# Decoder layer: selective scan, cross-attention and expert feed-forward over 32 sequences

A Trainium2 kernel in Tile, and a series of changes to it. Each change is traced through the code, then its result is given.

For each of 32 sequences the kernel runs a gated selective-scan mixer, a cross-attention block, and a feed-forward in which each of eight experts serves one block of positions. The work is written as Python generators, and `in_order` interleaves their steps on a modelled `Clock`, so the order of the code is the order in which the steps are chosen. Matmul results other than the scan's `b_bc` go to one-bank PSUM tiles of tag `mm`. `take`, `more` and `done` count these banks, while `ps_bu` holds the scan's inputs in banks of its own. SBUF pools of one to six buffers carry data from stage to stage, and records such as `us`, `gated` and `stored` hold a chain back until another chain has written its part.

## The inputs

The reference program's inputs, by name, type and shape:

~~~text
x: float32 [32, 256, 256]
ctx_1024: float32 [32, 256, 256]
L0_attn_W_in: float32 [1024, 256]
L0_attn_b_in: float32 [1024]
L0_attn_conv_w: float32 [512, 1, 3]
L0_attn_conv_b: float32 [512]
L0_attn_W_x: float32 [96, 512]
L0_attn_W_dt: float32 [512, 64]
L0_attn_b_dt: float32 [512]
L0_attn_A_log: float32 [512, 16]
L0_attn_W_out: float32 [256, 512]
L0_attn_b_out: float32 [256]
L0_xattn_w_q: float32 [256, 256]
L0_xattn_b_q: float32 [256]
L0_xattn_w_k: float32 [256, 256]
L0_xattn_b_k: float32 [256]
L0_xattn_w_v: float32 [256, 256]
L0_xattn_b_v: float32 [256]
L0_xattn_w_o: float32 [256, 256]
L0_xattn_b_o: float32 [256]
L0_ffn_w1: float32 [8, 256, 704]
L0_ffn_w3: float32 [8, 256, 704]
L0_ffn_w2: float32 [8, 704, 256]
~~~

## The kernel

This version passes the check below.

~~~python
from contextlib import ExitStack
import concourse.bass as bass
import concourse.tile as tile
from concourse import mybir
from concourse.masks import make_identity
from concourse._compat import with_exitstack
F32 = mybir.dt.float32
AF = mybir.ActivationFunctionType
ALU = mybir.AluOpType
AX = mybir.AxisListType
PSUM = bass.MemoryType.PSUM
DRAM = bass.MemoryType.DRAM
P = 128
B, L, D = 32, 256, 256
DI, NS, DTR = 512, 16, 64
NDC = DI // P
CHUNK = 64
NL = 8
DL = 16
NQ = NS // NL
GB = 2
STRIP = DL * GB
NBLK = DI // STRIP
NJ = P // STRIP
STEPS = B * NBLK
AHEAD = 3
HBUFS = 6
RING = 6
H, DK = 16, 16
NG = 4
XP = DTR + 1 + 2 * NS
E, FF = 8, 704
NFC = 6
CT = L // E
LANDING = 4.5
PATIENCE = 15.0
MARGIN = 0.5
EPS = 1e-5
class Clock:
    def __init__(self):
        self.at = {"PE": 0.0, "ACT": 0.0, "DVE": 0.0, "POOL": 0.0, "SP": 0.0}
        self.base = 0.0
        self.now = 0.0
    def spend(self, engine, us, after=0.0):
        self.at[engine] = max(self.at[engine], after, self.base) + us
        return self.at[engine] + 0.3
class Chain:
    def __init__(self, gen, lag):
        self.gen, self.lag, self.over = gen, lag, False
        self.ready, self.engine = 0.0, "SP"
    def time(self):
        t = self.ready() if callable(self.ready) else self.ready
        return t if t is None or self.engine != "DVE" else t + MARGIN
    def step(self, clock, base):
        clock.base = base
        try:
            self.ready, self.engine = next(self.gen)
        except StopIteration:
            self.over = True
def in_order(clock, chains):
    while True:
        live = [(c, c.time()) for c in chains if not c.over]
        if not live:
            return
        able = [(max(t, clock.at[c.engine]), t + c.lag, n, c) for n, (c, t) in enumerate(live)
                if t is not None]
        assert able, "no chain can go on"
        first = min(able)
        rivals = [x for x in able if x[3].engine == first[3].engine and x[0] <= first[0] + 0.15]
        start, _, _, c = min(rivals, key=lambda x: x[1:3])
        clock.now = max(clock.now, start)
        c.step(clock, start)
@with_exitstack
def decoder_kernel(ctx: ExitStack, tc: tile.TileContext, a: dict, out: bass.AP):
    nc = tc.nc
    clock = Clock()
    spend = clock.spend
    cpool = ctx.enter_context(tc.tile_pool(name="const", bufs=1))
    dram = ctx.enter_context(tc.tile_pool(name="dram", bufs=1, space=DRAM))
    ident = cpool.tile([P, P], F32, name="ident")
    make_identity(nc, ident)
    power = cpool.tile([P, 2, 1], F32, name="power")
    nc.gpsimd.memset(power, -0.5)
    x2d = dram.tile([B, L, D], F32, name="x2d")
    ph = ctx
    ph.enter_context(tc.manual_schedule())
    wp = ph.enter_context(tc.tile_pool(name="w", bufs=1))
    keep = ph.enter_context(tc.tile_pool(name="keep", bufs=1))
    unit1 = ph.enter_context(tc.tile_pool(name="unit1", bufs=1))
    unit2 = ph.enter_context(tc.tile_pool(name="unit2", bufs=2))
    unit3 = ph.enter_context(tc.tile_pool(name="unit3", bufs=3))
    esp = ph.enter_context(tc.tile_pool(name="esp", bufs=4))
    ldp = ph.enter_context(tc.tile_pool(name="ldp", bufs=AHEAD + 1))
    hp = ph.enter_context(tc.tile_pool(name="hp", bufs=HBUFS))
    small = ph.enter_context(tc.tile_pool(name="small", bufs=4))
    bcd = ph.enter_context(tc.tile_pool(name="bcd", bufs=2, space=DRAM))
    ps_bu = ph.enter_context(tc.tile_pool(name="ps_bu", bufs=1, space=PSUM))
    ps_mm = ph.enter_context(tc.tile_pool(name="ps_mm", bufs=RING, space=PSUM))
    xs, x1s, cts = {}, {}, {}
    def load_x(b):
        xs[b] = unit2.tile([P, 2, D], F32, tag="x", name=f"x_{b}")
        nc.sync.dma_start(xs[b], a["x"][b].rearrange("(t p) d -> p t d", p=P))
        xs_at[b] = clock.now + LANDING
    def load_x1(b):
        x1s[b] = unit2.tile([P, 2, D], F32, tag="x1", name=f"x1_{b}")
        nc.sync.dma_start(x1s[b], a["x"][b].rearrange("(t p) d -> p t d", p=P))
    def load_ctx(b):
        cts[b] = unit1.tile([P, 2, L], F32, tag="ctxT", name=f"ctxT_{b}")
        nc.sync.dma_start(cts[b], a["ctxT"][b].rearrange("(k p) t -> p k t", p=P))
    def weight(name, rows, cols):
        t = wp.tile([P, rows // P, cols], F32, name=name)
        nc.sync.dma_start(t, a[name].rearrange("(k p) c -> p k c", p=P))
        return t
    def column(name, cols):
        t = wp.tile([P, cols], F32, name=name)
        nc.sync.dma_start(t, a[name])
        return t
    def row(name):
        t = wp.tile([P, D], F32, name=name)
        nc.sync.dma_start(t, a[name].partition_broadcast(P))
        return t
    def heads(n):
        w = wp.tile([P, 2, D], F32, name="w_" + n)
        src = a["w_" + n].rearrange("(k p) (h c) -> p k h c", p=P, c=32)
        for k in range(2):
            dst = w[:, k].rearrange("p (h c) -> p h c", c=DK)
            nc.sync.dma_start(dst, src[:, k, :, :DK])
        bias = wp.tile([P, 2], F32, name="b_" + n)
        for h in range(H):
            r = DK * (h % 8)
            j = 32 * (h % 4)
            src = a["b_" + n][j : j + DK, h // 4 : h // 4 + 1]
            nc.sync.dma_start(bias[r : r + DK, h // 8 : h // 8 + 1], src)
        return w, bias
    w_in = weight("w_in", D, 2 * DI)
    b_in = column("b_in", 2 * NDC)
    conv_w = column("conv_w", NDC * 3)
    conv_b = column("conv_b", NDC)
    w_x = wp.tile([P, NDC, XP], F32, name="w_x")
    nc.gpsimd.memset(w_x[:, :, DTR : DTR + 1], 0.0)
    src = a["w_x"].rearrange("(k p) c -> p k c", p=P)
    nc.sync.dma_start(w_x[:, :, :DTR], src[:, :, :DTR])
    nc.sync.dma_start(w_x[:, :, DTR + 1 :], src[:, :, DTR:])
    w_dt = wp.tile([DTR + 1, DI], F32, name="w_dt")
    nc.sync.dma_start(w_dt[:DTR], a["w_dt"])
    for c in range(NDC):
        src = a["b_dt"][:, c : c + 1].rearrange("p o -> o p")
        nc.sync.dma_start(w_dt[DTR:, c * P : (c + 1) * P], src)
    one = wp.tile([P, 1], F32, name="one")
    nc.gpsimd.memset(one, 0.0)
    nc.gpsimd.memset(one[DTR : DTR + 1], 1.0)
    a_neg = wp.tile([P, NJ, GB, NDC * NQ], F32, name="a_neg")
    src = a["a_log"].rearrange("(j r g) (k n) -> j g k r n", r=DL, g=GB, n=NL)
    for k in range(NDC * NQ):
        for j in range(NJ):
            for g in range(GB):
                nc.sync.dma_start(a_neg[:, j, g, k : k + 1], src[j, g, k].unsqueeze(2))
    nc.scalar.preload_act_table_set("natural_log_exp_and_others")
    nc.scalar.activation(a_neg, a_neg, AF.Exp)
    nc.vector.tensor_scalar_mul(a_neg, a_neg, -1.0)
    b_out = row("b_out")
    w_k, b_k = heads("k")
    w_v = weight("w_v", D, D)
    w_out = weight("w_out", DI, D)
    w_q, b_q = heads("q")
    w_o = weight("w_o", D, D)
    b_o = row("b_o")
    b_v = wp.tile([P, 2, 1], F32, name="b_v")
    nc.sync.dma_start(b_v, a["b_v"].rearrange("(k p o) -> p k o", p=P, o=1))
    xpad = keep.tile([P, NDC, L + 2], F32, name="xpad")
    for i in range(2):
        nc.vector.tensor_scalar_mul(xpad[:, :, i], b_in[:, :NDC], -1.0)
    for k in range(3):
        t = small.tile([P, NDC], F32, tag="ln_st", name="tap_b")
        tap = conv_w.rearrange("p (c k) -> p c k", k=3)[:, :, k]
        nc.vector.tensor_tensor(t, b_in[:, :NDC], tap, ALU.mult)
        nc.vector.tensor_tensor(conv_b, conv_b, t, ALU.add)
    taps = keep.tile([P, NDC * 3, P], F32, name="taps")
    for i in range(NDC * 3):
        nc.vector.tensor_scalar_mul(taps[:, i, :], ident, conv_w[:, i : i + 1])
    das = []
    for i in range(3):
        t = keep.tile([P, GB, NQ, L], F32, name=f"da_{i}")
        nc.gpsimd.memset(t, 0.0)
        das.append(t)
    sel_y = keep.tile([P, GB, STRIP], F32, name="sel_y")
    nc.gpsimd.memset(sel_y, 0.0)
    for g in range(GB):
        at = sel_y[:, g].rearrange("p (r g) -> p g r", g=GB)[:, g]
        nc.gpsimd.memset(at, 1.0)
        for base, sign in ((0, 1), (NL - 1, -1)):
            nc.gpsimd.affine_select(
                out=at,
                in_=at,
                compare_op=ALU.is_ge,
                fill=0.0,
                base=base,
                pattern=[[-sign * NL, DL]],
                channel_multiplier=sign,
            )
    sel_b = keep.tile([XP - NS, NQ, P], F32, name="sel_b")
    nc.gpsimd.memset(sel_b, 0.0)
    nc.gpsimd.affine_select(
        out=sel_b.rearrange("k q (r n) -> k q r n", n=NL),
        in_=sel_b.rearrange("k q (r n) -> k q r n", n=NL),
        compare_op=ALU.not_equal,
        fill=1.0,
        base=-DTR - 1,
        pattern=[[-NL, NQ], [0, DL], [-1, NL]],
        channel_multiplier=1,
    )
    v = keep.tile([P, 2, H, 32], F32, name="v")
    nc.gpsimd.memset(v, 0.0)
    nc.gpsimd.memset(v[:, :, :, DK : DK + 1], 1.0)
    kT = keep.tile([P, NG, L], F32, name="kT")
    nc.gpsimd.memset(kT, 1.0)
    qT = keep.tile([P, NG, L], F32, name="qT")
    tops = keep.tile([P, 2, H], F32, name="tops")
    asking = []
    free = [0.0] * RING
    def take(n, rank, t):
        asking.append(rank)
        def when():
            if len(free) < n or min(asking) < rank:
                return None
            return max(t, sorted(free)[n - 1])
        yield when, "PE"
        asking.remove(rank)
        free.sort()
        del free[:n]
    def more(n):
        if sum(t <= clock.now for t in free) < n or len(asking) > 1 and min(asking) < 2:
            return 0
        free.sort()
        del free[:n]
        return n
    def done(n, t):
        free.extend(n * [t])
    def bank(name):
        return ps_mm.tile([P, 2 * L], F32, tag="mm", name=name)
    bv = unit1.tile([P, 2, P], F32, tag="xT", name="bv")
    nc.vector.tensor_copy(bv, b_v.to_broadcast([P, 2, P]))
    ps = bank("ps_bv")
    for k in range(2):
        nc.tensor.matmul(ps[:, :D], bv[:, k, :], w_o[:, k, :], start=(k == 0), stop=(k == 1))
    nc.vector.tensor_tensor(b_o, ps[:, :D], b_o, ALU.add)
    MM = 0.47
    EV = {1: 0.47, 2: 0.6, 4: 1.06}
    VE = {1: 0.41, 2: 0.69}
    GP = {1: 0.7, 2: 1.27, 4: 2.36}
    def layernorm(tiles, t):
        n = len(tiles)
        mv = small.tile([P, n, 2], F32, tag="ln_mv", name="ln_mv")
        for i, x in enumerate(tiles):
            st = small.tile([P, 6], F32, tag="ln_st", name="ln_st")
            nc.vector.bn_stats(st, x)
            nc.vector.bn_aggr(mv[:, i, :], st)
        yield spend("DVE", 0.6 * n, t), "POOL"
        rstd = small.tile([P, n, 1], F32, tag="ln_rstd", name="ln_rstd")
        nc.gpsimd.tensor_scalar_add(rstd, mv[:, :, 1:2], EPS)
        nc.gpsimd.tensor_tensor(rstd, rstd, power[:, :n, :], ALU.pow)
        off = small.tile([P, n, 1], F32, tag="ln_off", name="ln_off")
        nc.gpsimd.tensor_tensor(off, mv[:, :, 0:1], rstd, ALU.mult)
        nc.gpsimd.tensor_scalar_mul(off, off, -1.0)
        yield spend("POOL", 1.5), "ACT"
        for i, x in enumerate(tiles):
            nc.scalar.activation(
                x, x, AF.Identity, bias=off[:, i, :], scale=rstd[:, i, :]
            )
        return spend("ACT", 0.6 * n)
    def transposes(src):
        ps = bank("ps_tr").rearrange("p (k t n) -> p k t n", k=2, t=2)
        for k in range(2):
            for t in range(2):
                nc.tensor.transpose(ps[:, k, t, :], src[:, t, k * P : (k + 1) * P], ident)
        return ps.rearrange("p k t n -> p k (t n)"), spend("PE", 0.6)
    def product(name, lefts, rights):
        ps = bank(name).rearrange("p (j n) -> p j n", j=2)
        for j in range(2):
            terms = list(zip(lefts(j), rights(j)))
            for k, (l, r) in enumerate(terms):
                nc.tensor.matmul(ps[:, j, :], l, r, start=(k == 0), stop=(k == len(terms) - 1))
        return ps, spend("PE", 2 * len(terms) * MM)
    def biased(dst, f, bias, ps, c2, first=0):
        for c in (2 * c2, 2 * c2 + 1):
            nc.scalar.activation(
                dst[:, c], ps[:, c % 2], f, bias=bias[:, first + c : first + c + 1]
            )
        return spend("ACT", 2 * EV[1])
    xs_at, xps, dds, sress, bcds, ygs, us, spread, silus = {}, {}, {}, {}, {}, {}, {}, {}, []
    gated, stored = {}, []
    def exps():
        nc.scalar.preload_act_table_set("natural_log_exp_and_others")
        spend("ACT", 1.28)
    def pre(b):
        yield from take(1, 3, xs_at[b])
        ps, t = transposes(xs.pop(b))
        yield t, "ACT"
        xT = unit1.tile([P, 2, L], F32, tag="xT", name=f"xT_{b}")
        nc.scalar.copy(xT, ps)
        t = tx = spend("ACT", EV[2])
        done(1, t)
        def project(m2):
            return product(
                "ps_in",
                lambda j: [w_in[:, k, (2 * m2 + j) * P : (2 * m2 + j + 1) * P] for k in range(2)],
                lambda j: [xT[:, k, :] for k in range(2)],
            )
        if b + 1 < B:
            yield t + LANDING, "SP"
            load_x(b + 1)
        yield from take(2, 3, t)
        pss = []
        for m2 in range(2):
            ps, t = project(m2)
            pss.append((ps, t))
            yield t - 0.3, "PE"
        for m2, (ps, t) in enumerate(pss):
            yield t, "ACT"
            nc.scalar.copy(xpad[:, 2 * m2 : 2 * m2 + 2, 2:], ps)
            t = spend("ACT", EV[2])
            done(1, t)
        while b >= 3 and b - 3 not in gated:
            yield lambda: gated.get(b - 3), "PE"
        sres = unit3.tile([P, NDC, L], F32, tag="sres", name=f"sres_{b}")
        for m2 in range(2):
            yield from take(1, 3, tx)
            ps, tg = project(m2 + 2)
            yield tg, "ACT"
            tg = biased(sres, AF.Identity, b_in, ps, m2, NDC)
            done(1, tg)
        yield from take(2, 3, t)
        pss = []
        for c2 in range(2):
            ps, t = product(
                "ps_conv",
                lambda j: [taps[:, 3 * (2 * c2 + j) + k, :] for k in range(3)],
                lambda j: [xpad[:, 2 * c2 + j, k : k + L] for k in range(3)],
            )
            pss.append(ps)
            yield t - 0.3, "PE" if c2 == 0 else "ACT"
        spend("ACT", 1.28)
        u = unit2.tile([P, NDC, L], F32, tag="u", name=f"u_{b}")
        for c2 in range(2):
            t = biased(u, AF.Silu, conv_b, pss[c2], c2)
            done(1, t)
        us[b] = u, t
        nc.scalar.activation(sres, sres, AF.Silu)
        spend("ACT", EV[4])
        sress[b] = sres
        while silus:
            silus.pop(0)()
        exps()
    def sizes(b):
        yield lambda: us[b][1] if b in us else None, "PE"
        u, t = us[b]
        yield from take(1, 3, t)
        ps = bank("ps_x")[:, :L]
        for k in range(NDC):
            nc.tensor.matmul(
                ps[:XP], w_x[:, k, :], u[:, k, :], start=(k == 0), stop=(k == NDC - 1)
            )
        yield spend("PE", NDC * MM), "ACT"
        xp = unit2.tile([P, L], F32, tag="xp", name=f"xp_{b}")
        nc.scalar.activation(xp[:XP], ps[:XP], AF.Identity, bias=one[:XP])
        t = spend("ACT", EV[1])
        done(1, t)
        xps[b] = xp
        bcds[b] = bcd.tile([NS, L], F32, tag="bcd", name=f"bcd_{b}")
        yield t, "SP"
        nc.sync.dma_start(bcds[b], xp[XP - NS : XP])
        yield from take(2, 3, t)
        pss = []
        for c2 in range(2):
            pss.append(
                product(
                    "ps_dt",
                    lambda j: [w_dt[:, (2 * c2 + j) * P : (2 * c2 + j + 1) * P]],
                    lambda j: [xp[: DTR + 1]],
                )
            )
        yield pss[0][1], "ACT"
        z = unit1.tile([P, NDC, L], F32, tag="delta", name=f"delta_{b}")
        e = unit1.tile([P, NDC, L], F32, tag="e", name=f"ez_{b}")
        for c2, (ps, t) in enumerate(pss):
            cc = slice(2 * c2, 2 * c2 + 2)
            nc.scalar.activation(e[:, cc], ps, AF.Abs)
            nc.scalar.activation(z[:, cc], ps, AF.Relu)
            t = spend("ACT", 2 * EV[2], t)
            done(1, t)
        nc.scalar.activation(e, e, AF.Exp, scale=-1.0)
        yield spend("ACT", EV[4]), "POOL"
        for c in range(NDC):
            lost = unit1.tile([P, L], F32, tag="lost", name=f"lost_{b}")
            nc.gpsimd.tensor_scalar(lost, e[:, c], 1.0, -1.0, op0=ALU.add, op1=ALU.add)
            nc.gpsimd.tensor_tensor(lost, e[:, c], lost, ALU.subtract)
            nc.gpsimd.tensor_tensor(z[:, c], z[:, c], lost, ALU.add)
            yield spend("POOL", 3 * GP[1]), "POOL" if c < NDC - 1 else "ACT"
        nc.scalar.activation(e, e, AF.Ln, bias=1.0)
        yield spend("ACT", EV[4]), "POOL"
        nc.gpsimd.tensor_tensor(z, z, e, ALU.add)
        yield spend("POOL", GP[4]), "POOL"
        while b >= 2 and b - 2 not in gated:
            yield lambda: gated.get(b - 2), "SP"
        dds[b] = bcd.tile([2, DI, L], F32, tag="dd", name=f"dd_{b}")
        nc.sync.dma_start(dds[b][0].rearrange("(c p) t -> p c t", p=P), z)
        load_c(b)
        nc.gpsimd.tensor_tensor(u, z, u, ALU.mult)
        t = spend("POOL", GP[4])
        yield t, "SP"
        nc.sync.dma_start(dds[b][1].rearrange("(c p) t -> p c t", p=P), u)
        spread[b] = t + 3.0
        del us[b]
    def steps():
        for b in range(B):
            yield from sizes(b)
    def pres():
        for b in range(B):
            yield lambda: 0.0 if len(us) < 2 else None, "PE"
            yield from pre(b)
        while silus:
            silus.pop(0)()
    loads, lds_at, c_bcs, b_bcs, das_of, bus, hs = {}, {}, {}, {}, {}, {}, {}
    decayed, recurred, summable = {}, {}, {}
    h_free = [0.0] * HBUFS
    def load_step(i):
        b, k = divmod(i, NBLK)
        t = ldp.tile([P, 2, GB, L], F32, tag="ld", name=f"ld_{b}_{k}")
        for s in range(2):
            src = dds[b][s, k * STRIP : (k + 1) * STRIP].rearrange("(r g) t -> r (g t)", g=GB)
            nc.sync.dma_start(
                t[:, s].rearrange("p g t -> p (g t)"),
                src.unsqueeze(1).to_broadcast([DL, NL, GB * L]),
            )
        loads[i] = t
        lds_at[i] = clock.now + LANDING
    def load_c(b):
        t = unit2.tile([P, NQ, L], F32, tag="c_bc", name=f"c_bc_{b}")
        for q in range(NQ):
            src = bcds[b][q * NL : (q + 1) * NL]
            nc.sync.dma_start(t[:, q], src.unsqueeze(0).to_broadcast([DL, NL, L]))
        c_bcs[b] = t
    def spread_b(b):
        t = ps_bu.tile([P, NQ, L], F32, tag="b_bc", name=f"b_bc_{b}")
        xp = xps.pop(b)
        for q in range(NQ):
            nc.tensor.matmul(t[:, q, :], sel_b[:, q, :], xp[: XP - NS], start=True, stop=True)
        b_bcs[b] = t, spend("PE", NQ * MM)
    def decays():
        for i in range(STEPS):
            yield lambda: (
                None
                if i not in loads or (i >= len(das) and i - len(das) not in recurred)
                else max(lds_at[i], recurred.get(i - len(das), 0.0))
            ), "ACT"
            k = i % NBLK
            c, j = k // NJ, k % NJ
            da = das_of[i] = das[i % len(das)]
            for g in range(GB):
                for q in range(NQ):
                    nc.scalar.activation(
                        da[:, g, q].rearrange("p (k t) -> p k t", t=CHUNK)[:, :, 1:],
                        loads[i][:, 0, g].rearrange("p (k t) -> p k t", t=CHUNK)[:, :, 1:],
                        AF.Exp,
                        scale=a_neg[:, j, g, c * NQ + q : c * NQ + q + 1],
                    )
            decayed[i] = spend("ACT", GB * NQ * 0.5)
    def scan():
        for i in range(AHEAD):
            yield lambda: spread.get(0), "SP"
            load_step(i)
        spread_b(0)
        for i in range(STEPS):
            b, k = divmod(i, NBLK)
            if i + AHEAD < STEPS:
                yield lambda: spread.get((i + AHEAD) // NBLK), "SP"
                load_step(i + AHEAD)
            yield max(lds_at[i], b_bcs[b][1], recurred.get(i - 1, 0.0) - 0.3 - MARGIN), "DVE"
            b_bc = b_bcs[b][0]
            for g in range(GB):
                if g:
                    yield t - 0.3 - MARGIN, "DVE"
                bu = ps_bu.tile([P, NQ, L], F32, tag="bu", name="bu")
                nc.vector.tensor_tensor(
                    bu, loads[i][:, 1, g].unsqueeze(1).to_broadcast([P, NQ, L]), b_bc, ALU.mult
                )
                t = spend("DVE", 0.71)
                if g == GB - 1:
                    del loads[i]
                    if k == NBLK - 1 and b + 1 < B:
                        yield t, "PE"
                        spread_b(b + 1)
                t -= 0.3 + MARGIN
                if g == 0:
                    yield lambda: (
                        max(t, decayed[i], min(h_free)) if i in decayed and h_free else None
                    ), "DVE"
                    h_free.sort()
                    del h_free[0]
                    h = hs[i] = hp.tile([P, GB, NQ, L], F32, tag="h", name="h")
                else:
                    yield t, "DVE"
                nc.vector.tensor_tensor_scan(
                    h[:, g].rearrange("p q t -> p (q t)"),
                    das_of[i][:, g].rearrange("p q t -> p (q t)"),
                    bu.rearrange("p q t -> p (q t)"),
                    0.0,
                    op0=ALU.mult,
                    op1=ALU.add,
                )
                t = spend("DVE", 1.23)
            del das_of[i]
            recurred[i] = t
    def weighted():
        for i in range(STEPS):
            yield lambda: recurred.get(i), "POOL"
            c_bc = c_bcs[i // NBLK].unsqueeze(1).to_broadcast([P, GB, NQ, L])
            nc.gpsimd.tensor_tensor(hs[i], hs[i], c_bc, ALU.mult)
            summable[i] = spend("POOL", GP[4])
    def sums():
        for i in range(NJ - 1, STEPS, NJ):
            b, c = i // NBLK, i % NBLK // NJ
            yield lambda: None if c == 0 and len(ygs) == 2 else summable.get(i), "PE"
            yield from take(1, 1, summable[i])
            y = bank("y")[:, :L]
            for g in range(GB):
                for q in range(NQ):
                    for j in range(NJ):
                        nc.tensor.matmul(
                            y[32 * j : 32 * j + 32, :],
                            sel_y[:, g, :],
                            hs[i - NJ + 1 + j][:, g, q, :],
                            start=(g == 0 and q == 0),
                            stop=(g == GB - 1 and q == NQ - 1),
                            tile_position=(0, 32 * j),
                            skip_group_check=True,
                        )
            t = spend("PE", GB * NQ * MM + 0.1)
            h_free.extend(NJ * [t])
            for j in range(NJ):
                del hs[i - j]
            yield t, "DVE"
            if c == 0:
                ygs[b] = unit2.tile([P, NDC, L], F32, tag="yg", name=f"yg_{b}")
            nc.vector.tensor_tensor(ygs[b][:, c, :], y, sress[b][:, c, :], ALU.mult)
            t = spend("DVE", VE[1])
            done(1, t)
            if c == NDC - 1:
                gated[b] = t
    kts, x1Ts, attended, oSs, ending = {}, {}, [], [], []
    def spread_heads(dst, flat):
        for g in range(NG):
            for j in range(4):
                h = 4 * g + j
                r = DK * (h % 8)
                nc.sync.dma_start(dst[32 * j : 32 * j + DK, g, :], flat[r : r + DK, h // 8, :])
    def keys():
        for b in range(B):
            load_ctx(b)
            t0 = clock.now + LANDING
            yield lambda: max(t0, attended[-1] if b else 0.0) if len(attended) >= b else None, "PE"
            ctxT = cts.pop(b)
            yield from take(1, 4, t0)
            ps, t = product(
                "ps_qk",
                lambda j: [w_k[:, k, j * P : (j + 1) * P] for k in range(2)],
                lambda j: [ctxT[:, k, :] for k in range(2)],
            )
            yield t, "ACT"
            flat = unit1.tile([P, 2, L], F32, tag="k_flat", name=f"k_flat_{b}")
            tk = biased(flat, AF.Identity, b_k, ps, 0)
            done(1, tk)
            yield tk, "SP"
            spread_heads(kT, flat)
            tk = clock.now + LANDING
            yield from take(1, 4, t0)
            ps, t = product(
                "ps_v",
                lambda t: [ctxT[:, k, t * P : (t + 1) * P] for k in range(2)],
                lambda t: [w_v[:, k, :] for k in range(2)],
            )
            yield t, "ACT"
            nc.scalar.copy(v[:, :, :, :DK], ps.rearrange("p t (h d) -> p t h d", d=DK))
            t = spend("ACT", EV[2])
            done(1, t)
            kts[b] = max(t, tk)
    def mixes():
        for b in range(B):
            if b >= 2:
                yield lambda: stored[b - 2] + 3.0 if len(stored) >= b - 1 else None, "SP"
            load_x1(b)
            yield clock.now + LANDING, "POOL"
            x1 = x1s[b]
            nc.gpsimd.tensor_tensor(
                x1, x1, b_out.unsqueeze(1).to_broadcast([P, 2, D]), ALU.add
            )
            spend("POOL", GP[2])
            yield lambda: gated.get(b), "PE"
            yield from take(1, 2, gated[b])
            yg = ygs.pop(b)
            ps, t = product(
                "ps_out",
                lambda t: [yg[:, k, t * P : (t + 1) * P] for k in range(NDC)],
                lambda t: [w_out[:, k, :] for k in range(NDC)],
            )
            yield t, "DVE"
            nc.vector.tensor_tensor(x1, ps, x1, ALU.add)
            t = spend("DVE", VE[2])
            done(1, t)
            t = yield from layernorm([x1[:, t, :] for t in range(2)], t)
            yield lambda: None if x1Ts else t, "PE"
            yield from take(1, 2, t)
            ps, t = transposes(x1)
            yield t, "ACT"
            x1T = unit1.tile([P, 2, L], F32, tag="x1T", name=f"x1T_{b}")
            nc.scalar.copy(x1T, ps)
            t = spend("ACT", EV[2])
            done(1, t)
            x1Ts[b] = x1T, t
            yield t, "POOL"
            nc.gpsimd.tensor_tensor(x1, x1, b_o.unsqueeze(1).to_broadcast([P, 2, D]), ALU.add)
            spend("POOL", GP[2])
    def attn(b):
        yield lambda: x1Ts[b][1] if b in x1Ts else None, "PE"
        x1, (x1T, tx) = x1s.pop(b), x1Ts[b]
        yield from take(1, 2, tx)
        ps, t = product(
            "ps_qk",
            lambda j: [w_q[:, k, j * P : (j + 1) * P] for k in range(2)],
            lambda j: [x1T[:, k, :] for k in range(2)],
        )
        yield t, "ACT"
        flat = unit1.tile([P, 2, L], F32, tag="q_flat", name=f"q_flat_{b}")
        tq = biased(flat, AF.Identity, b_q, ps, 0)
        done(1, tq)
        yield tq, "SP"
        spread_heads(qT, flat)
        tq = clock.now + LANDING
        del x1Ts[b]
        yield lambda: max(tq, kts[b]) if b in kts else None, "PE"
        def scores(heads, left, right, n):
            ss = [bank("s").rearrange("p (t n) -> p t n", t=2) for _ in heads]
            for t in range(2):
                for h, s in zip(heads, ss):
                    g, r = h // 4, 32 * (h % 4)
                    nc.tensor.matmul(
                        s[:, t, :],
                        left[r : r + n, g, t * P : (t + 1) * P],
                        right[r : r + n, g, :],
                        start=True,
                        stop=True,
                    )
            return ss, spend("PE", 2 * MM + 0.2)
        h = 0
        while h < H:
            yield from take(2, 2, tq)
            n = 2 + more(2 if h % 4 == 0 else 0)
            ss, ts = scores(range(h, h + n), qT, kT, DK)
            for s in ss:
                yield ts, "DVE"
                nc.vector.tensor_reduce(tops[:, :, h], s, AX.X, ALU.max)
                t = spend("DVE", VE[2])
                done(1, t)
                h += 1
        yield from take(1, 2, t)
        ps = bank("ps_m")[: 2 * H, :P]
        nc.tensor.transpose(ps, tops.rearrange("p t h -> p (t h)"), ident)
        yield spend("PE", 0.2), "ACT"
        rows = unit1.tile([2 * H, P], F32, tag="rows", name=f"rows_{b}")
        nc.scalar.activation(rows, ps, AF.Identity, scale=-1.0)
        t = spend("ACT", 0.35)
        done(1, t)
        yield t, "SP"
        for t in range(2):
            for g in range(NG):
                for j in range(4):
                    h = t * H + 4 * g + j
                    r = 32 * j + DK
                    nc.sync.dma_start(qT[r : r + 1, g, t * P : (t + 1) * P], rows[h : h + 1, :])
        tq = clock.now + LANDING
        def attend(g, ess):
            oT = bank("ps_oT")[:, :L]
            for k in range(2):
                for j in range(4):
                    nc.tensor.matmul(
                        oT[32 * j : 32 * j + 32, :],
                        v[:, k, 4 * g + j, :],
                        ess[j][:, k, :],
                        start=(k == 0),
                        stop=(k == 1),
                        tile_position=(0, 32 * j),
                        skip_group_check=True,
                    )
            return oT, spend("PE", 2 * MM + 0.15)
        last, oS, te = None, None, 0.0
        for g in range(NG + 1):
            ess = []
            while g < NG and len(ess) < 4:
                yield from take(2, 2, tq)
                n = 2 + more(0 if ess else 2)
                h = 4 * g + len(ess)
                ss, ts = scores(range(h, h + n), kT, qT, DK + 1)
                if g and not ess:
                    yield from take(1, 0, te)
                    oT, to = attend(g - 1, last)
                for s in ss:
                    yield ts, "ACT"
                    es = esp.tile([P, 2, L], F32, tag="es", name="es")
                    nc.scalar.activation(es, s, AF.Exp, scale=1.0 / DK**0.5)
                    ess.append(es)
                    te = spend("ACT", EV[2])
                    done(1, te)
            last, before = ess, last
            if g == NG:
                yield from take(1, 2, te)
                oT, to = attend(g - 1, before)
                attended.append(to)
            if g:
                if g % 2:
                    yield lambda: None if oSs else to, "ACT"
                    oS = unit1.tile([P, 2, L], F32, tag="oT", name="oS")
                else:
                    yield to, "ACT"
                nc.scalar.copy(oS[:, (g - 1) % 2, :], oT)
                t = spend("ACT", EV[1])
                done(1, t)
            if g and g % 2 == 0:
                oSs.append((oS, t))
        ending.append(x1)
    def finishes():
        for b in range(B):
            yield from finish(b)
    def finish(b):
        att = unit1.tile([P, 2, H, DK], F32, tag="att", name=f"att_{b}")
        HH = H // 2
        for g2 in range(2):
            yield lambda: oSs[0][1] if oSs else None, "PE"
            yield from take(1, 2, oSs[0][1])
            oS = oSs[0][0]
            ps = bank("ps_oB").rearrange("p (t j n) -> p t j n", t=2, j=2)
            for n in range(2):
                for j in range(2):
                    nc.tensor.transpose(ps[:, n, j, :], oS[:, j, n * P : (n + 1) * P], ident)
            del oSs[0]
            yield spend("PE", 0.6), "DVE"
            o = ps.rearrange("p t g (j c) -> p t (g j) c", c=32)
            rec = small.tile([P, 2, HH, 1], F32, tag="rec", name="rec")
            nc.vector.reciprocal(rec, o[:, :, :, DK : DK + 1])
            nc.vector.tensor_tensor(
                att[:, :, g2 * HH : (g2 + 1) * HH, :],
                o[:, :, :, :DK],
                rec.to_broadcast([P, 2, HH, DK]),
                ALU.mult,
            )
            t = spend("DVE", 0.7)
            done(1, t)
        x1 = ending.pop(0)
        yield from take(1, 2, t)
        ps, t = transposes(att.rearrange("p t h d -> p t (h d)"))
        yield t, "ACT"
        aT = unit1.tile([P, 2, L], F32, tag="aT", name=f"aT_{b}")
        nc.scalar.copy(aT, ps)
        t = spend("ACT", EV[2])
        done(1, t)
        yield from take(1, 2, t)
        ps, t = product(
            "ps_o",
            lambda t: [aT[:, k, t * P : (t + 1) * P] for k in range(2)],
            lambda t: [w_o[:, k, :] for k in range(2)],
        )
        yield t, "DVE"
        nc.vector.tensor_tensor(x1, ps, x1, ALU.add)
        t = spend("DVE", VE[2])
        done(1, t)
        t = yield from layernorm([x1[:, t, :] for t in range(2)], t)
        yield t, "SP"
        nc.sync.dma_start(x2d[b].rearrange("(t p) d -> p t d", p=P), x1)
        stored.append(t)
    def attns():
        for b in range(B):
            yield from attn(b)
    REST = FF - (NFC - 1) * P
    FOUR = P // CT
    LATE = 2
    UNITS = [
        ((b, b + FOUR), (e, e)) for b in range(0, B - LATE * FOUR, 2 * FOUR) for e in range(E)
    ] + [
        ((b, b), (e, e + 1)) for b in range(B - LATE * FOUR, B, FOUR) for e in range(0, E, 2)
    ]
    todo = list(range(len(UNITS)))
    w_at, w_tiles, x_at, xes = {}, {}, {}, {}
    class Buffers:
        def __init__(self, own):
            self.own, self.units = own, []
            self.free = {"w13": [0.0, 0.0], "w2": [0.0] if own else 3 * [0.0]}
        def w13(self):
            if self.own:
                t = unit2.tile([P, 2, FF], F32, tag="w13", name="w13")
                return [t[:, k] for k in range(2)]
            return [ldp.tile([P, FF], F32, tag="ld", name="w13y") for _ in range(2)]
        def w2(self):
            if self.own:
                t = unit1.tile([P, NFC, D], F32, tag="w2", name="w2")
                return [t[:, :3], t[:, 3:]]
            return [hp.tile([P, 3, D], F32, tag="h", name="w2y") for _ in range(2)]
        def h(self, u, n):
            m = 2 * L // n
            if self.own:
                t = unit1.tile([P, 3 * m, n], F32, tag="h_ff", name=f"h_{u}")
                return [t[:, b * m : b * m + m, :] for b in range(3)]
            return [
                pool.tile([P, m, n], F32, tag=tag, name=f"h_{tag}_{u}")
                for pool, tag in ((unit1, "delta"), (unit1, "e"), (unit2, "u"))
            ]
        def x(self, u):
            pool, tag = (unit2, "xe") if self.own else (unit3, "sres")
            return pool.tile([P, 2, D], F32, tag=tag, name=f"xe_{u}")
        def xT(self, u):
            tag = "x2T" if self.own else "xT"
            return unit1.tile([P, 2, 2, P], F32, tag=tag, name=f"x2T_{u}")
    def fetches(bufs, kind):
        n = 0
        yield lambda: 0.0 if bufs.own or len(gated) == B else None, "SP"
        while todo or n < len(bufs.units):
            if n == len(bufs.units):
                bufs.units.append(todo.pop(0))
            u = bufs.units[n]
            n += 1
            for which in ("w1", "w3") if kind == "w13" else ("w2",):
                for e in sorted(set(UNITS[u][1])):
                    yield lambda: min(bufs.free[kind]) if bufs.free[kind] else None, "SP"
                    bufs.free[kind].remove(min(bufs.free[kind]))
                    if kind == "w13":
                        t = bufs.w13()
                        for k in range(2):
                            nc.sync.dma_start(t[k], a[which][e, k * P : (k + 1) * P])
                    else:
                        t = bufs.w2()
                        src = a["w2"][e, : 3 * P].rearrange("(k p) d -> p k d", p=P)
                        nc.sync.dma_start(t[0], src)
                        src = a["w2"][e, 3 * P : 5 * P].rearrange("(k p) d -> p k d", p=P)
                        nc.sync.dma_start(t[1][:, :2, :], src)
                        nc.sync.dma_start(t[1][:REST, 2, :], a["w2"][e, 5 * P :])
                    w_tiles[u, which, e] = t
                    w_at[u, which, e] = clock.now + 2 * LANDING
    def rows_of(t, u, j):
        (b, e) = UNITS[u][0][j], UNITS[u][1][j]
        return t[b : b + FOUR, CT * e : CT * (e + 1), :]
    def load_xe(bufs, u):
        xes[u] = bufs.x(u)
        for j in range(2):
            nc.sync.dma_start(xes[u][:, j, :], rows_of(x2d, u, j))
        x_at[u] = clock.now + LANDING
    def input_of(u):
        last = UNITS[u][0][1] + FOUR - 1
        return stored[last] + 3.0 if len(stored) > last else None
    def expert_unit(bufs, u, follower):
        es = UNITS[u][1]
        pair = es[0] != es[1]
        n = P if pair else 2 * P
        m_in = 2 * L // n
        ee = sorted(set(es))
        FS = [(e, f) for e in ee for f in range(NFC - 1)] + [(e, NFC - 1) for e in ee]
        if u not in xes:
            yield lambda: input_of(u), "SP"
            load_xe(bufs, u)
        xe = xes.pop(u)
        yield from take(1, 3, x_at[u])
        ps = bank("ps_xe").rearrange("p (k e n) -> p k e n", k=2, e=2)
        for k in range(2):
            for e in range(2):
                nc.tensor.transpose(ps[:, k, e, :], xe[:, e, k * P : (k + 1) * P], ident)
        yield spend("PE", 0.6), "ACT"
        x2T = bufs.xT(u)
        nc.scalar.copy(x2T, ps)
        tx = spend("ACT", EV[2])
        done(1, tx)
        def hidden(which, b):
            ps = bank("ps_h").rearrange("p (i n) -> p i n", n=n)
            for i in range(m_in):
                e, f = FS[m_in * b + i]
                m = min(P, FF - f * P)
                for k in range(2):
                    right = x2T[:, k, es.index(e), :] if pair else x2T[:, k]
                    nc.tensor.matmul(
                        ps[:m, i, :],
                        w_tiles[u, which, e][k][:, f * P : f * P + m],
                        right,
                        start=(k == 0),
                        stop=(k == 1),
                    )
            return ps, spend("PE", 2 * m_in * (0.28 if pair else MM))
        def weights(which, b):
            need = [(u, which, FS[m_in * b + i][0]) for i in range(m_in)]
            return lambda: max(w_at[x] for x in need) if all(x in w_at for x in need) else None
        def parts(b):
            if m_in * b + m_in <= len(FS) - len(ee):
                return [(P, 0, m_in)]
            return [(P, 0, m_in - len(ee)), (REST, m_in - len(ee), m_in)]
        h = bufs.h(u, n)
        direct = len(stored) == B
        th = []
        for b in range(3):
            yield weights("w1", b), "PE"
            yield from take(1, 3, max(tx, weights("w1", b)()))
            ps, t = hidden("w1", b)
            yield t, "ACT"
            for m, i, j in parts(b):
                if direct:
                    nc.scalar.activation(h[b][:m, i:j, :], ps[:m, i:j, :], AF.Silu)
                else:
                    nc.scalar.copy(h[b][:m, i:j, :], ps[:m, i:j, :])
            tc_ = spend("ACT", EV[2] * len(parts(b)))
            done(1, tc_)
        bufs.free["w13"] += len(ee) * [t]
        def silu():
            for b in range(3):
                for m, i, j in parts(b):
                    nc.scalar.activation(h[b][:m, i:j, :], h[b][:m, i:j, :], AF.Silu)
            th.append(spend("ACT", 2.4))
        if direct:
            th.append(tc_)
        else:
            if len(spread) < B:
                silus.append(silu)
                yield lambda: th[0] if th else tc_ + PATIENCE, "ACT"
                if not th:
                    silus.remove(silu)
            if not th:
                spend("ACT", 1.28)
                silu()
                exps()
        for b in range(3):
            yield weights("w3", b), "PE"
            yield from take(1, 3, max(th[0] - 2, weights("w3", b)()))
            ps, t = hidden("w3", b)
            yield max(t, th[0]), "DVE"
            for m, i, j in parts(b):
                at_ = h[b][:m, i:j, :]
                nc.vector.tensor_tensor(at_, at_, ps[:m, i:j, :], ALU.mult)
            ts = spend("DVE", VE[2] + 0.1 * (len(parts(b)) - 1))
            done(1, ts)
        bufs.free["w13"] += len(ee) * [t]
        f = follower()
        if f is not None and input_of(f) is not None:
            load_xe(bufs, f)
        yield from take(1, 3, ts)
        po = bank("ps_down").rearrange("p (e n) -> p e n", e=2)
        for j in range(2):
            e = es[j]
            if j == 0 or pair:
                yield lambda: max(ts, w_at[u, "w2", e]) if (u, "w2", e) in w_at else None, "PE"
            terms = [i for i in range(len(FS)) if FS[i][0] == e]
            for i in terms:
                f = FS[i][1]
                m = min(P, FF - f * P)
                cols = slice(0, P) if pair else slice(j * P, (j + 1) * P)
                nc.tensor.matmul(
                    po[:, j, :],
                    h[i // m_in][:m, i % m_in, cols],
                    w_tiles[u, "w2", e][f // 3][:m, f % 3, :],
                    start=(i == terms[0]),
                    stop=(i == terms[-1]),
                )
            t = spend("PE", NFC * MM)
            if j == 1 or pair:
                bufs.free["w2"].append(t)
        yield t, "DVE"
        nc.vector.tensor_tensor(xe, po, xe, ALU.add)
        t = spend("DVE", VE[2])
        done(1, t)
        t = yield from layernorm([xe[:, j, :] for j in range(2)], t)
        yield t, "SP"
        for j in range(2):
            nc.sync.dma_start(rows_of(out, u, j), xe[:, j, :])
    def units(bufs):
        n = 0
        while todo or n < len(bufs.units):
            yield lambda: 0.0 if n < len(bufs.units) or not todo else None, "SP"
            if n < len(bufs.units):
                u = bufs.units[n]
                n += 1
                follower = lambda: bufs.units[n] if n < len(bufs.units) else None
                yield from expert_unit(bufs, u, follower)
    load_x(0)
    xs_at[0] = LANDING
    chains = [
        Chain(decays(), -3.0),
        Chain(weighted(), -2.0),
        Chain(scan(), 0.0),
        Chain(sums(), 0.0),
        Chain(mixes(), -3.0),
        Chain(attns(), -3.0),
        Chain(finishes(), -3.0),
        Chain(pres(), 1.0),
        Chain(steps(), 0.5),
        Chain(keys(), 1.5),
    ]
    for own in (True, False):
        bufs = Buffers(own)
        chains += [Chain(fetches(bufs, "w13"), 0.0), Chain(fetches(bufs, "w2"), 0.0)]
        chains += [Chain(units(bufs), 3.0)]
    in_order(clock, chains)
def _laid_out(i):
    import numpy as np
    def heads(w):
        p = np.zeros((H, 32) + w.shape[1:], w.dtype)
        p[:, :DK] = w.reshape((H, DK) + w.shape[1:])
        return p
    def columns(v):
        v = v.reshape(-1, P, int(np.prod(v.shape[1:], dtype=int)))
        return v.transpose(1, 0, 2).reshape(P, -1)
    b_k = heads(i["L0_xattn_b_k"])
    b_k[:, DK] = 1.0
    return {
        "x": i["x"],
        "ctxT": i["ctx_1024"].transpose(0, 2, 1),
        "w_in": i["L0_attn_W_in"].T,
        "b_in": columns(i["L0_attn_b_in"]),
        "conv_w": columns(i["L0_attn_conv_w"]),
        "conv_b": columns(i["L0_attn_conv_b"]),
        "w_x": i["L0_attn_W_x"].T,
        "w_dt": i["L0_attn_W_dt"].T,
        "b_dt": columns(i["L0_attn_b_dt"]),
        "a_log": columns(i["L0_attn_A_log"]),
        "w_out": i["L0_attn_W_out"].T,
        "b_out": i["L0_attn_b_out"],
        "w_q": heads(i["L0_xattn_w_q"]).reshape(NG * P, D).T,
        "b_q": columns(heads(i["L0_xattn_b_q"]).reshape(-1)),
        "w_k": heads(i["L0_xattn_w_k"]).reshape(NG * P, D).T,
        "b_k": columns(b_k.reshape(-1)),
        "w_v": i["L0_xattn_w_v"].T,
        "b_v": i["L0_xattn_b_v"],
        "w_o": i["L0_xattn_w_o"].T,
        "b_o": i["L0_xattn_b_o"],
        "w1": i["L0_ffn_w1"],
        "w3": i["L0_ffn_w3"],
        "w2": i["L0_ffn_w2"],
    }
def kernel(**inputs):
    import numpy as np
    import concourse.bacc as bacc
    from concourse.bass_utils import run_bass_kernel_spmd
    nc = bacc.Bacc("TRN2", target_bir_lowering=False, num_devices=1)
    arrays, aps = {}, {}
    for name, v in _laid_out({k: np.asarray(v) for k, v in inputs.items()}).items():
        v = np.ascontiguousarray(v)
        arrays[f"in_{name}"] = v
        aps[name] = nc.dram_tensor(
            f"in_{name}", v.shape, mybir.dt.from_np(v.dtype), kind="ExternalInput"
        ).ap()
    out = nc.dram_tensor("out", (B, L, D), F32, kind="ExternalOutput").ap()
    with tile.TileContext(nc) as tc:
        decoder_kernel(tc, aps, out)
    r = run_bass_kernel_spmd(nc, [arrays], core_ids=[0])
    return r.results[0]["out"]
~~~

## The check

Each version is built for the chip and then run in the instruction-level simulator with its race detector on. The run must end, and the outputs must be finite and agree with the reference within bounds. A version can fail by a data race (a PSUM bank conflict among them), a semaphore race, a deadlock, NaN or inf, wrong values, a read of memory that it has not written, or a refusal by the build. The simulator fills memory that was never written with NaN and refuses most reads of bytes that still belong to an earlier tile. Tile gives a tile its slot at its first write; tiles of one tag take their slots in the order in which the code first writes them, while other ready work may be reordered; a deadlock over slots is found when the kernel is built.

## Change 1, to the kernel above

~~~diff
--- before.py
+++ after.py
@@ -390,12 +390,13 @@
             done(1, t)
         nc.scalar.activation(e, e, AF.Exp, scale=-1.0)
         yield spend("ACT", EV[4]), "POOL"
-        for c in range(NDC):
-            lost = unit1.tile([P, L], F32, tag="lost", name=f"lost_{b}")
-            nc.gpsimd.tensor_scalar(lost, e[:, c], 1.0, -1.0, op0=ALU.add, op1=ALU.add)
-            nc.gpsimd.tensor_tensor(lost, e[:, c], lost, ALU.subtract)
-            nc.gpsimd.tensor_tensor(z[:, c], z[:, c], lost, ALU.add)
-            yield spend("POOL", 3 * GP[1]), "POOL" if c < NDC - 1 else "ACT"
+        for h in range(2):
+            cc = slice(2 * h, 2 * h + 2)
+            lost = unit1.tile([P, 2, L], F32, tag="lost", name=f"lost_{b}")
+            nc.gpsimd.tensor_scalar(lost, e[:, cc], 1.0, -1.0, op0=ALU.add, op1=ALU.add)
+            nc.gpsimd.tensor_tensor(lost, e[:, cc], lost, ALU.subtract)
+            nc.gpsimd.tensor_tensor(z[:, cc], z[:, cc], lost, ALU.add)
+            yield spend("POOL", 3 * GP[2]), "POOL" if h == 0 else "ACT"
         nc.scalar.activation(e, e, AF.Ln, bias=1.0)
         yield spend("ACT", EV[4]), "POOL"
         nc.gpsimd.tensor_tensor(z, z, e, ALU.add)
~~~

The softplus correction in `sizes` now runs as two passes over pairs of chunks instead of four passes over single chunks, with `lost` widened from `[P, L]` to `[P, 2, L]`. Two things are to be checked: whether all SBUF pools together still fit in a partition with the wider `lost`, and whether the two slices `cc` apply the same correction to every chunk of `e` and `z` exactly once.

The SBUF pools open in the order `const`, `w`, `keep`, `unit1`, `unit2`, `unit3`, `esp`, `ldp`, `hp`, `small`, and every tile is padded to 32 bytes per partition. The Trainium skill's page "SBUF — State Buffer" gives 224 KiB per partition less 16 KiB of DMA scratch, which is 212,992 bytes. `const` takes 544, `w` 26,656 and `keep` 36,256. In `unit1`, `lost` grows from 1,024 to 2,048 bytes, so the pool takes 41,472. `unit2` takes 2 × 23,040, `unit3` 12,288, `esp` 8,192, `ldp` 4 × 4,096 and `hp` 6 × 4,096.

These nine come to 212,448 bytes and leave no more than 544. `small` has five tags of 32, 32, 32, 32 and 64 bytes in four buffers, so it needs 768. It is the last SBUF pool and finds no room.

The slices `cc` are `0:2` and `2:4`, and `NDC` is 4. Each chunk of `e` is read and each chunk of `z` is corrected once, so the arithmetic holds, but the pools cannot be laid out.

Verdict: the build refuses it.

Result: the version was refused by the build.

~~~text
ValueError: Not enough space for pool "small" with 0.75 kb per partition, max_allocated=0 in MemoryType.SB. There was 0.375 kb per partition left
  Pool allocated at kernel.py:95
  line 1055, in kernel: decoder_kernel(tc, aps, out)
~~~

## Change 2, to the kernel above

~~~diff
--- before.py
+++ after.py
@@ -25,7 +25,7 @@
 STEPS = B * NBLK
 AHEAD = 3
 HBUFS = 6
-RING = 6
+RING = 5
 H, DK = 16, 16
 NG = 4
 XP = DTR + 1 + 2 * NS
~~~

The change sets `RING` to 5, so `ps_mm` has five slots for tag `mm` and the `free` list starts with five entries. Two things are to be checked: whether `take` and `more` always leave some chain in `in_order` able to go on with five banks, and whether every `bank` tile finds a slot whose earlier tile's last reader does not wait on work behind it.

Every `take` asks for one or two of the five entries in `free`. Only four places wait on another chain while holding banks. `attn` holds up to four score banks, `2 + more(2)`, when it calls `take(1, 0, te)`. It also holds `oT` when it takes a group's second pair of score banks and, for odd `g`, until `oSs` is empty, and `expert_unit` holds `po` until its `w2` weights are fetched. In the first case one bank remains, and rank 0 bars every other asker. The other holders go on at fixed times or at a `w2` fetch, which needs no bank, and then return theirs. In the other cases one `oT` and two `po` leave two banks, the largest request, so `attn` gets its pair, and `finish` gets its bank and reaches `del oSs[0]`. The banks never leave `able` empty.

`take` or `more` removes an entry before a chain's `bank` tile is written, and `done` returns it after the tile's last reader is written. At each first write at most four earlier `mm` tiles still lack a reader. One of five slots therefore waits only on earlier code. With `b_bc` and `bu`, seven of eight PSUM banks are used.

Verdict: it passes the check.

Result: the version passed the check.

## Change 3, to the kernel above

~~~diff
--- before.py
+++ after.py
@@ -390,12 +390,13 @@
             done(1, t)
         nc.scalar.activation(e, e, AF.Exp, scale=-1.0)
         yield spend("ACT", EV[4]), "POOL"
-        for c in range(NDC):
-            lost = unit1.tile([P, L], F32, tag="lost", name=f"lost_{b}")
-            nc.gpsimd.tensor_scalar(lost, e[:, c], 1.0, -1.0, op0=ALU.add, op1=ALU.add)
-            nc.gpsimd.tensor_tensor(lost, e[:, c], lost, ALU.subtract)
-            nc.gpsimd.tensor_tensor(z[:, c], z[:, c], lost, ALU.add)
-            yield spend("POOL", 3 * GP[1]), "POOL" if c < NDC - 1 else "ACT"
+        for h in range(2):
+            cc = slice(2 * h, 2 * h + 2)
+            lost = unit1.tile([P, 2, L], F32, tag="xT", name=f"lost_{b}")
+            nc.gpsimd.tensor_scalar(lost, e[:, cc], 1.0, -1.0, op0=ALU.add, op1=ALU.add)
+            nc.gpsimd.tensor_tensor(lost, e[:, cc], lost, ALU.subtract)
+            nc.gpsimd.tensor_tensor(z[:, cc], z[:, cc], lost, ALU.add)
+            yield spend("POOL", 3 * GP[2]), "POOL" if h == 0 else "ACT"
         nc.scalar.activation(e, e, AF.Ln, bias=1.0)
         yield spend("ACT", EV[4]), "POOL"
         nc.gpsimd.tensor_tensor(z, z, e, ALU.add)
~~~

The softplus correction in `sizes` now runs in two passes over chunk pairs, and `lost` becomes a `[P, 2, L]` tile under tag `xT`. Two things are to be checked: whether the two slices `cc` correct every chunk of `e` and `z` exactly once, and whether each `lost` can get the single `xT` slot without waiting on reads of `pre`'s `xT` that depend on later GpSimd work.

The slices are `0:2` and `2:4` with `NDC` 4, so each chunk is corrected once, and `lost` needs 2,048 bytes, as `xT` does.

Tag `xT` has one slot. With `us[2]` set, `del us[1]` at the end of `sizes(1)` opens both `pre(3)` and `sizes(2)`. `pre(3)` writes `xT` with one copy after one transpose step. `sizes(2)` must first pass two products, `xp`, `Abs`, `Relu` and `Exp`, so `xT` has the slot first. `project(2)` and `project(3)` read that `xT`, but `pre(3)` writes them only after `gated[0]`. That takes 16 scan steps of 3.88 µs, about 62, while `sizes(1)` and the front of `sizes(2)` spend about 29.

So `lost` of batch 2 waits on GpSimd for those reads. Their banks share tag `mm` with batch 0's last `y` and come after it. That `y` needs `weighted` for steps 12 to 15, written behind `lost`; `tc.manual_schedule()` keeps the written order, and the skill's page "PSUM — Partial Sum Buffer" calls GpSimd's queue strict FIFO. The circle closes. With `h` tiles unreleased, `scan` stops, its four `ld` slots stay held, and the next load waits too.

Verdict: it deadlocks.

Result: the version deadlocked.

~~~text
DeadlockException: Deadlock detected!
Tile lost_2_819 (needed by I-820, InstTensorScalarPtr from kernel.py::396) is waiting for a slot of tag 'xT' of pool 'unit1' (bufs=1); all of that tag's slots are held by xT_3_752.
Tile ld_1_2_954 (needed by I-955, InstDMACopy from kernel.py::432) is waiting for a slot of tag 'ld' of pool 'ldp' (bufs=4); all of that tag's slots are held by ld_0_14_870, ld_0_15_888, ld_1_0_905, ld_1_1_938.
If the tiles on a line above must be live at the same time, raise bufs= for their tag or give some of them another tag.
  line 1054, in kernel: with tile.TileContext(nc) as tc:
~~~

## Change 4, on top of change 2

~~~diff
--- before.py
+++ after.py
@@ -477,40 +477,32 @@
                 load_step(i + AHEAD)
             yield max(lds_at[i], b_bcs[b][1], recurred.get(i - 1, 0.0) - 0.3 - MARGIN), "DVE"
             b_bc = b_bcs[b][0]
-            for g in range(GB):
-                if g:
-                    yield t - 0.3 - MARGIN, "DVE"
-                bu = ps_bu.tile([P, NQ, L], F32, tag="bu", name="bu")
-                nc.vector.tensor_tensor(
-                    bu, loads[i][:, 1, g].unsqueeze(1).to_broadcast([P, NQ, L]), b_bc, ALU.mult
-                )
-                t = spend("DVE", 0.71)
-                if g == GB - 1:
-                    del loads[i]
-                    if k == NBLK - 1 and b + 1 < B:
-                        yield t, "PE"
-                        spread_b(b + 1)
-                t -= 0.3 + MARGIN
-                if g == 0:
-                    yield lambda: (
-                        max(t, decayed[i], min(h_free)) if i in decayed and h_free else None
-                    ), "DVE"
-                    h_free.sort()
-                    del h_free[0]
-                    h = hs[i] = hp.tile([P, GB, NQ, L], F32, tag="h", name="h")
-                else:
-                    yield t, "DVE"
-                nc.vector.tensor_tensor_scan(
-                    h[:, g].rearrange("p q t -> p (q t)"),
-                    das_of[i][:, g].rearrange("p q t -> p (q t)"),
-                    bu.rearrange("p q t -> p (q t)"),
-                    0.0,
-                    op0=ALU.mult,
-                    op1=ALU.add,
-                )
-                t = spend("DVE", 1.23)
-            del das_of[i]
-            recurred[i] = t
+            bu = ps_bu.tile([P, GB, NQ, L], F32, tag="bu", name="bu")
+            nc.vector.tensor_tensor(
+                bu,
+                loads[i][:, 1].unsqueeze(2).to_broadcast([P, GB, NQ, L]),
+                b_bc.unsqueeze(1).to_broadcast([P, GB, NQ, L]),
+                ALU.mult,
+            )
+            t = spend("DVE", 1.23)
+            if k == NBLK - 1 and b + 1 < B:
+                yield t, "PE"
+                spread_b(b + 1)
+            t -= 0.3 + MARGIN
+            yield lambda: max(t, decayed[i], min(h_free)) if i in decayed and h_free else None, "DVE"
+            del loads[i]
+            h_free.sort()
+            del h_free[0]
+            h = hs[i] = hp.tile([P, GB, NQ, L], F32, tag="h", name="h")
+            nc.vector.tensor_tensor_scan(
+                h.rearrange("p g q t -> p (g q t)"),
+                das_of.pop(i).rearrange("p g q t -> p (g q t)"),
+                bu.rearrange("p g q t -> p (g q t)"),
+                0.0,
+                op0=ALU.mult,
+                op1=ALU.add,
+            )
+            recurred[i] = spend("DVE", 2.29)
     def weighted():
         for i in range(STEPS):
             yield lambda: recurred.get(i), "POOL"
~~~

In `scan`, the per-`g` multiply and scan are merged into one of each per step, over a `bu` tile of `[P, GB, NQ, L]`. Two things are to be checked: whether the larger `bu`, `b_bc` and the five `mm` slots fit in the eight PSUM banks, and whether the zeros in `das_of[i]` restart the recurrence where the merged scan passes from one `g` to the next.

`bu` is now 2 × 2 × 256 fp32 values, 4,096 bytes, and `b_bc` is 2,048. The Trainium skill's page "PSUM — Partial Sum Buffer" gives eight banks of 2 KiB per partition. `bu` takes two, `b_bc` one and the five `mm` slots five, which is exactly eight. The multiply reads `loads[i]` from SBUF and `b_bc` from PSUM, and the scan reads the decays from SBUF and `bu` from PSUM, so each instruction has one PSUM input.

The three tiles in `das` are set to 0.0 once, and `decays` writes only `[:, :, 1:]` of each 64-column chunk. Columns 0, 64, 128 and 192 of every `(g, q)` row stay zero. In the flattened scan `g = 1` begins at element 512, column 0 of its first row, where the state is multiplied by zero and becomes `bu`. The broadcasts pair `loads[i]` at `(g, t)` with `b_bc` at `(q, t)`.

`del loads[i]` stands after the wait for `decayed[i]`, so `decays` still finds its load. Both readers of load `i - 1` precede the write of load `i + 3`, and the four `ld` slots suffice.

Verdict: it passes the check.

Result: the version passed the check.

## Change 5, on top of change 4

~~~diff
--- before.py
+++ after.py
@@ -390,12 +390,13 @@
             done(1, t)
         nc.scalar.activation(e, e, AF.Exp, scale=-1.0)
         yield spend("ACT", EV[4]), "POOL"
-        for c in range(NDC):
-            lost = unit1.tile([P, L], F32, tag="lost", name=f"lost_{b}")
-            nc.gpsimd.tensor_scalar(lost, e[:, c], 1.0, -1.0, op0=ALU.add, op1=ALU.add)
-            nc.gpsimd.tensor_tensor(lost, e[:, c], lost, ALU.subtract)
-            nc.gpsimd.tensor_tensor(z[:, c], z[:, c], lost, ALU.add)
-            yield spend("POOL", 3 * GP[1]), "POOL" if c < NDC - 1 else "ACT"
+        for h in range(2):
+            cc = slice(2 * h, 2 * h + 2)
+            lost = unit1.tile([P, 2, L], F32, tag="lost", name=f"lost_{b}")
+            nc.gpsimd.tensor_scalar(lost, e[:, cc], 1.0, -1.0, op0=ALU.add, op1=ALU.add)
+            nc.gpsimd.tensor_tensor(lost, e[:, cc], lost, ALU.subtract)
+            nc.gpsimd.tensor_tensor(z[:, cc], z[:, cc], lost, ALU.add)
+            yield spend("POOL", 3 * GP[2]), "POOL" if h == 0 else "ACT"
         nc.scalar.activation(e, e, AF.Ln, bias=1.0)
         yield spend("ACT", EV[4]), "POOL"
         nc.gpsimd.tensor_tensor(z, z, e, ALU.add)
~~~

The softplus correction in `sizes` now runs as two passes over chunk pairs, with `lost` of shape `[P, 2, L]`, in the version whose `scan` handles both `g` at once. Two things are to be checked: whether the `lost` slices match `e[:, cc]` and `z[:, cc]` and cover all `NDC` chunks, and whether the SBUF pools still fit in a partition with the wider `lost`.

`h` runs over 0 and 1, so `cc` is `0:2` and then `2:4`. `e[:, cc]`, `z[:, cc]` and `lost` all have shape `[P, 2, L]`, and the two passes cover the four chunks once. `e` itself is left unchanged for `AF.Ln`. The correction is right.

The merged `scan` enlarges only `bu`, which lies in PSUM; its `h` and `ld` tiles keep 4,096 bytes each. SBUF offers at most 224 KiB per partition less 16 KiB of DMA scratch, 212,992 bytes, and tiles are padded to 32 bytes. The nine `unit1` tags of 2,048 bytes make 18,432. `delta` and `e` add 8,192, `w2` and `h_ff` 12,288, `rows` 512 and the wider `lost` 2,048, for 41,472. Around it stand `const` with 544, `w` 26,656, `keep` 36,256, `unit2` 46,080, `unit3` 12,288, `esp` 8,192, `ldp` 16,384 and `hp` 24,576.

The sum is 212,448 bytes, so no more than 544 remain for `small`, which opens last. Its tags need 192 bytes in each of four buffers, 768 in all. The pool does not fit, and the build stops there.

Verdict: the build refuses it.

Result: the version was refused by the build.

~~~text
ValueError: Not enough space for pool "small" with 0.75 kb per partition, max_allocated=0 in MemoryType.SB. There was 0.375 kb per partition left
  Pool allocated at kernel.py:95
  line 1047, in kernel: decoder_kernel(tc, aps, out)
~~~
